# A change to a kernel

A Trainium2 kernel in raw Bass. Each change is traced through the code before it is run; then its result is given, and at the end why.

## The inputs

From the reference program:

~~~python
kernel_name = 'mk_xattn_ffn_d2_seqx_r4_6bf1f6'
~~~

The reference program's inputs, by name, type and shape:

~~~text
x: float32 [16, 128, 512]
ctx_2048: float32 [16, 128, 512]
L0_xattn_Wi: float32 [1536, 16]
L0_xattn_bi: float32 [16]
L0_xattn_Wf: float32 [1536, 16]
L0_xattn_bf: float32 [16]
L0_xattn_ln_scale: float32 [512]
L0_ffn_rms_weight: float32 [512]
L0_ffn_router_w: float32 [512, 8]
L0_ffn_w_gate: float32 [8, 512, 256]
L0_ffn_w_up: float32 [8, 512, 256]
L0_ffn_w_down: float32 [8, 256, 512]
L0_ffn_sw_gate: float32 [512, 256]
L0_ffn_sw_up: float32 [512, 256]
L0_ffn_sw_down: float32 [256, 512]
L1_xattn_q_w: float32 [512, 2048]
L1_xattn_q_b: float32 [2048]
L1_xattn_k_w: float32 [512, 2048]
L1_xattn_k_b: float32 [2048]
L1_xattn_v_w: float32 [512, 2048]
L1_xattn_v_b: float32 [2048]
L1_xattn_ki_w: float32 [512, 2048]
L1_xattn_ki_b: float32 [2048]
L1_xattn_vi_w: float32 [512, 2048]
L1_xattn_vi_b: float32 [2048]
L1_xattn_o_w: float32 [2048, 512]
L1_xattn_o_b: float32 [512]
L1_xattn_nq_s: float32 [2048]
L1_xattn_nkt_s: float32 [2048]
L1_xattn_nki_s: float32 [2048]
L1_ffn_weight: float32 [512, 512]
L1_ffn_bias: float32 [512]
~~~

## The kernel

This version passes the check below. Parts that the changes do not touch are left out, as marked.

~~~python
from contextlib import ExitStack
import numpy as np
import concourse.bass as bass
from concourse import mybir
F32 = mybir.dt.float32
F32R = mybir.dt.float32r
BF16 = mybir.dt.bfloat16
U32 = mybir.dt.uint32
ALU = mybir.AluOpType
ACT = mybir.ActivationFunctionType
AX = mybir.AxisListType.X
P = 128
B, S, D = 16, 128, 512
T = B * S
C = D // P
GB = 4
G = B // GB
N = GB * S
H0, DH0 = 16, 32
E, F = 8, 256
FC = F // P
TILES = 2 * T // P + E - 1
# ... lines 23 to 25 left out
FIRST = 1
class Own:
    def __init__(self, eng, sem):
        self.eng, self.sem, self.base, self.done, self.i, self.per = eng, sem, 0, 0, 0, 0
# ... lines 30 to 38 left out
class Phase:
# ... lines 40 to 49 left out
    def sb(self, name, shape, dt=F32):
        return self.stack.enter_context(self.nc.sbuf_tensor(f"{self.name}_{name}", shape, dt))
    def sem(self, name):
        self.sems.append(self.nc.alloc_semaphore(name=f"{self.name}_{name}"))
        return self.sems[-1]
    def hold(self, eng, sem):
        eng.sem_inc(sem, 1)
    def block(self):
        return self.stack.enter_context(self.nc.Block())
# ... lines 59 to 66 left out
        self.nc, self.K = nc, K
# ... lines 68 to 88 left out
        block = ph.block()
        @block.gpsimd
        def _(pool):
            nc.gpsimd.memset(K.ident[:], 0.0).then_inc(blank, 1)
            nc.gpsimd.memset(K.eps5[:], 1e-5)
            nc.gpsimd.memset(K.eps6[:], 1e-6)
            nc.gpsimd.memset(K.ones[:], 1.0).then_inc(blank, 1)
            pool.wait_ge(blank, 2)
            nc.gpsimd.affine_select(out=K.ident[:], in_=K.ident[:], compare_op=ALU.not_equal, fill=1.0,
                                    base=0, pattern=[[-1, P]], channel_multiplier=1).then_inc(made, 1)
            pool.wait_ge(made, 1)
# ... lines 100 to 103 left out
        sb, sem = ph.sb, ph.sem
# ... lines 105 to 108 left out
        bias = sb("bias", [64, 1])
# ... lines 110 to 119 left out
        loaded_w, loaded_ctx = sem("loaded_w"), sem("loaded_ctx")
        masks, own_dve, own_act, own_pool = sem("masks"), sem("own_dve"), sem("own_act"), sem("own_pool")
        wsum, xn_done = sem("wsum"), sem("xn_done")
        turned, xT_done, cT_done = sem("turned"), sem("xT_done"), sem("cT_done")
# ... lines 124 to 127 left out
        held_act = sem("held_act")
        block = ph.block()
        ps = K.ps
# ... lines 131 to 146 left out
        def _(pool):
            own = Own(pool, own_pool)
            nc.gpsimd.memset(w_gate[:], 0.0)
            nc.gpsimd.memset(bias[:], 0.0).then_inc(masks, 1)
            nc.gpsimd.memset(keep[:], 1.0)
            own(nc.gpsimd.memset(pen[:], 0.0))
            nc.gpsimd.memset(keep[:, :, 0:1], 0.0)
            nc.gpsimd.memset(pen[:, :, 0:1], -FAR).then_inc(masks, 1)
            pool.wait_ge(masks, 2)
# ... lines 156 to 163 left out
            def body(g, first):
                for c in range(C):
                    act.wait_ge(turned, FIRST + g * (2 * C) + c + 1)
                    ph.hold(act, held_act)
                    nc.scalar.activation(M.ctxT[:, c, bass.ds(g * N, N)], ps[:, c, :], ACT.Copy).then_inc(cT_done, 1)
                if not first:
                    softplus()
                    act.wait_ge(logf_done, g)
                act.wait_ge(fmin_done, g + 1)
                own(nc.scalar.activation(f_abs[32:64, :], ps[32:64, 6, :], ACT.Abs, bias=bias[32:64, :]))
# ... lines 174 to 214 left out
            def body(g, first):
                for c in range(C):
                    dve.wait_ge(turned, FIRST + g * (2 * C) + C + c + 1)
                    nc.vector.tensor_copy(M.xnT[:, c, bass.ds(g * N, N)], ps[:, 4 + c % 2, :]).then_inc(xT_done, 1)
                normalise(1 if first else within(nc, (g + 1) & (G - 1), G - 1))
                if not first:
                    decays(g - 1)
                dve.wait_ge(gates_done, g + 1)
                own(nc.vector.tensor_scalar(irow[:], ps[0:32, 6, :], bias[0:32, :], None, ALU.add))
                nc.vector.tensor_scalar(f_min[32:64, :], ps[32:64, 6, :], bias[32:64, :], 0.0, ALU.add, ALU.min
                                        ).then_inc(fmin_done, 1)
# ... lines 226 to 268 left out
def heads(nc, K, M, ctx_dram, ln_scale, blank_dram):
    PER = H0
    PAIRS = PER // 2
    RING = 4
    with Phase(nc, "heads") as ph:
        sb, sem = ph.sb, ph.sem
# ... lines 275 to 291 left out
        loaded_w, loaded_ctx, masks, pick_done = sem("loaded_w"), sem("loaded_ctx"), sem("masks"), sem("pick_done")
        own_dve, own_pool, ctx1_done, kT_done, qz_done = sem("own_dve"), sem("own_pool"), sem("ctx1_done"), sem("kT_done"), sem("qz_done")
        qk, gb, arg_done, dec_done, c_done, pv, h_done = (
            sem("qk"), sem("gb"), sem("arg_done"), sem("dec_done"), sem("c_done"), sem("pv"), sem("h_done"))
# ... lines 296 to 298 left out
        held_act, held_pool, held_pe, held_sp, held_dve = (
            sem("held_act"), sem("held_pool"), sem("held_pe"), sem("held_sp"), sem("held_dve"))
        def after(g, n):
            if n < PER:
                return g, n
            return ((g + 1) % G if isinstance(g, int) else within(nc, (g + 1) & (G - 1), G - 1)), n - PER
# ... lines 305 to 309 left out
        block = ph.block()
        ps = K.ps
# ... lines 312 to 333 left out
        def _(pool):
# ... lines 335 to 350 left out
            def values(g, count):
                pool.wait_ge(loaded_ctx, (count + 1) * 16)
                ph.hold(pool, held_pool)
                nc.gpsimd.tensor_copy(ctx1[:, bass.ds(half(g), 1), :, :, 0:DH0].rearrange("p a b h e -> p (a b h) e"),
                                      ctx[:].rearrange("p b (h e) -> p (b h) e", e=DH0)).then_inc(ctx1_done, 1)
            pool.wait_ge(loaded_w, 16)
            values(0, 0)
# ... lines 358 to 368 stand in the diff
                                        small[:, 5].unsqueeze(2).broadcast_to([P, GB * H0, DH0]),
                                        ALU.mult).then_inc(norm_done, 1)
                pool.wait_ge(norm_done, FIRST + g)
                ph.hold(pool, held_pool)
                out = sq[:].rearrange("p (b h) e -> p b (h e)", b=GB)
                own(nc.gpsimd.tensor_tensor(out, out, lnb[:].unsqueeze(1).broadcast_to([P, GB, D]), ALU.mult))
# ... lines 375 to 378 left out
        def _(act):
            act.wait_ge(masks, 1)
            act.wait_ge(qz_blank, 1)
            nc.scalar.activation(pick[:], ident2[:], ACT.Copy).then_inc(pick_done, 1)
            def keys(g, c):
                nc.scalar.activation(kT[:, c, :], M.ctxT[:, c, bass.ds(g * N, N)], ACT.Copy).then_inc(kT_done, 1)
            def query(g, h):
                c, j = divmod(h, 4)
                r = slice(32 * j, 32 * j + 32)
                nc.scalar.activation(qz[r, c % 2, j, :], M.xnT[r, c, bass.ds(g * N, N)], ACT.Copy).then_inc(qz_done, 1)
# ... lines 389 to 409 left out
            def square(g):
# ... lines 411 to 417 left out
            def body(g, first):
# ... lines 419 to 491 left out
            def body(g, first):
                for n in range(PER):
                    argument(g, n + 2)
                    decayed(g, n + 1, first)
                    if not first:
                        for at, step in ((2, divisor), (3, mean), (10, variance), (13, factor)):
                            if n == at:
                                step(g - 1)
# ... lines 500 to 537 left out
        def _(pe):
# ... lines 539 to 561 left out
            def outputs(g, n, first):
# ... lines 563 to 567 left out
                for b in range(GB):
                    at = (b * 2 + n % 2) * (DH0 + 1)
# ... lines 570 to 572 left out
                ins.then_inc(pv, 1)
            def body(g, first):
                for n in range(PER):
                    maxima(g, n + 2, first)
                    if n % 2 == 0:
                        scores(g, n + 2, first)
                    outputs(g, n, first)
# ... lines 580 to 585 left out
def mlstm(nc, K, ctx_dram, Wi, bi, Wf, bf, ln_scale, blank_dram):
    with Phase(nc, "mlstm") as ph:
        M = Gates()
        M.xcT = ph.sb("xcT", [P, 2, C, T])
        M.xnT, M.ctxT = M.xcT[:, 0], M.xcT[:, 1]
        M.nat = ph.sb("nat", [P, 2, G, GB, H0])
# ... lines 592 to 735 stand in the diff
        idx = sb("idx", [P, B, 8], U32)
        pos = sb("pos", [P, B, 2])
        row = sb("row", [P, B])
        chosen = sb("chosen", [P, 2, B, E])
        both = sb("both", [P, B, E])
        number = sb("number", [P, B, E])
        tile_number = sb("tile_number", [P, TILES + 1, E])
        tile_size = sb("tile_size", [P, E, B])
        before = sb("before", [P, P])
# ... lines 745 to 748 left out
        full = sb("full", [P, E, B])
        tiles = sb("tiles", [P, E])
        tiles_incl = sb("tiles_incl", [P, E])
        base = sb("base", [P, E])
        place = sb("place", [P, B, E])
        at = sb("at", [P, 2, B])
# ... lines 755 to 761 stand in the diff
        def _(pool):
            iota = lambda t, pattern: nc.gpsimd.iota(t[:], pattern=pattern, base=0, channel_multiplier=0,
                                                     allow_small_or_imprecise_dtypes=True)
            iota(number, [[0, B], [1, E]])
            iota(tile_number, [[1, TILES + 1], [0, E]])
            iota(tile_size, [[0, E], [P, B]])
            nc.gpsimd.memset(keep[:], 1.0).then_inc(blank, 1)
            nc.gpsimd.affine_select(out=before[:], in_=K.ones[:], compare_op=ALU.is_ge, fill=0.0, base=-1,
                                    pattern=[[1, P]], channel_multiplier=-1)
            pool.wait_ge(blank, 1)
            nc.gpsimd.memset(keep[:, :, 0:1], 0.0).then_inc(numbered, 1)
        @block.scalar
# ... lines 774 to 779 stand in the diff
            wide = lambda v: v.unsqueeze(2).broadcast_to([P, B, E])
            own(nc.vector.tensor_reduce(row[:], logits[:], AX, ALU.max))
            nc.vector.tensor_tensor(logits[:], logits[:], wide(row[:]), ALU.subtract).then_inc(shifted, 1)
            dve.wait_ge(exped, 1)
            own(nc.vector.tensor_reduce(row[:], logits[:], AX, ALU.add))
# ... lines 785 to 797 left out
            nc.vector.tensor_tensor(both[:], chosen[:, 0], chosen[:, 1], ALU.add).then_inc(both_done, 1)
# ... lines 799 to 825 left out
            own(nc.vector.tensor_copy(R.expert[:], whose[:]))
        @block.tensor
        def _(pe):
            pe.wait_ge(both_done, 1)
            pe.wait_ge(numbered, 1)
# ... lines 831 to 858 stand in the diff
                for j in range(2):
                    nc.gpsimd.indirect_dma_start(
                        out=rows_dram, out_offset=bass.IndirectOffsetOnAxis(ap=R.slot[:, j, b:b + 1], axis=0),
                        in_=normal[:, b, :], in_offset=None).then_inc(sorted_rows, 16)
            for b in range(B):
                scatter(b)
# ... lines 865 to 874 stand in the diff
                    if u:
                        act.wait_ge(hid_done, 2 * u + f - 1)
                    nc.scalar.activation(gated[:, f, :], ps[:, 2 * f, :], ACT.Silu).then_inc(silu_done, 1)
                for f in range(FC):
                    act.wait_ge(hid_done, 2 * u + f + 1)
                    if u >= 2:
                        act.wait_ge(down, 4 * (u - 1))
                    nc.scalar.activation(hl[:, u % 2, f, :], hid[:, f, :], ACT.Copy).then_inc(hl_done, 1)
        @block.vector
        def _(dve):
            def add(u):
                for b in range(GB):
                    dve.wait_ge(down, 4 * u + b + 1)
# ... lines 888 to 894 stand in the diff
            for u in range(G):
                for f in range(FC):
# ... lines 897 to 899 left out
                    nc.vector.tensor_tensor(hid[:, f, :], gated[:, f, :], ps[:, 2 * f + 1, :],
                                            ALU.mult).then_inc(hid_done, 1)
                for f in range(FC):
                    dve.wait_ge(hl_done, 2 * u + f + 1)
                    dve.wait_ge(hid_done, 2 * u + f + 1)
                    nc.vector.tensor_tensor(ht[:, u % 2, f, :], hid[:, f, :], hl[:, u % 2, f, :].bitcast(F32),
                                            ALU.subtract).then_inc(ht_done, 1)
# ... lines 907 to 910 left out
        def _(pe):
            def up(u):
                cols = slice(u * N, (u + 1) * N)
# ... lines 914 to 942 left out
def routed_experts(nc, K, R, rows_dram, y_dram, rms, weights):
    GU, DN = C * 2 * F, FC * D
    ACT_CUTS, DVE_CUTS, POOL_CUTS = 3, 3, 2
    with Phase(nc, "routed") as ph:
        sb, sem = ph.sb, ph.sem
        raw = sb("raw", [P, 4, GU + DN])
        wl = sb("wl", [P, 2, GU + DN], F32R)
        wt = sb("wt", [P, 2, GU + DN], F32R)
        h = sb("h", [P, 2, D])
        wcol = sb("wcol", [P, C])
        lead = sb("lead", [P, 2, C, P], F32R)
        trail = sb("trail", [P, 2, C, P], F32R)
# ... lines 955 to 959 left out
        raw_loaded = [sem(f"raw_loaded{k}") for k in range(4)]
# ... lines 961 to 963 left out
        col_loaded, wl_done, wt_done, turned, lead_done, trail_done = (
            sem("col_loaded"), sem("wl_done"), sem("wt_done"), sem("turned"), sem("lead_done"), sem("trail_done"))
        gu, silu_done, hid_done, hid_turned, hl_done, ht_done, down, y_done = (
            sem("gu"), sem("silu_done"), sem("hid_done"), sem("hid_turned"), sem("hl_done"), sem("ht_done"),
            sem("down"), sem("y_done"))
        own_lead, held_pool, held_act, held_sp = sem("own_lead"), sem("held_pool"), sem("held_act"), sem("held_sp")
        block = ph.block()
        ps = K.ps
# ... lines 972 to 1203 left out
def combine(nc, K, R, y_dram):
    RING = 4
    with Phase(nc, "combine") as ph:
# ... lines 1207 to 1210 left out
        block = ph.block()
        @block.scalar
        def _(act):
            row_stats.root(act)
        @block.gpsimd
        def _(pool):
            for b in range(B):
                if b >= RING:
                    pool.wait_ge(acc_done, b - RING + 1)
                for j in range(2):
                    nc.gpsimd.indirect_dma_start(
                        out=y[:, b % RING, j, :], out_offset=None, in_=y_dram,
                        in_offset=bass.IndirectOffsetOnAxis(ap=R.slot[:, j, b:b + 1], axis=0)
                    ).then_inc(fetched[b % RING], 16)
        @block.vector
        def _(dve):
            for b in range(B):
# ... lines 1228 to 1234 left out
                nc.vector.scalar_tensor_tensor(xb, y[:, b % RING, 1, :], R.weight[:, 1, b:b + 1], xb, ALU.mult, ALU.add
                                               ).then_inc(acc_done, 1)
                if b:
                    row_stats.batch(b - 1)
# ... lines 1239 to 1245 stand in the diff
        raw = sb("raw", [P, C, W2])
        wl = sb("wl", [P, 2, C, W2], F32R)
        wt = sb("wt", [P, 2, C, W2], F32R)
        bias = sb("bias", [P, H1])
        head = sb("head", [P, 2, T])
        sq = sb("sq", [P, 2, N])
        total = sb("total", [P, T])
        raw_loaded, bias_loaded, wl_done, wt_done = sem("raw_loaded"), sem("bias_loaded"), sem("wl_done"), sem("wt_done")
        product, head_done, sq_done, acc_done, held = sem("product"), sem("head_done"), sem("sq_done"), sem("acc_done"), sem("held")
        stored = [sem("stored0"), sem("stored1")]
        sums, std_done, own_dve, blank = sem("sums"), sem("std_done"), sem("own_dve"), sem("blank")
# ... lines 1257 to 1262 stand in the diff
            def load(pair):
                sp.dma_start(raw[:], w_dram[:, bass.ds(pair * W2, W2)].rearrange("(c p) n -> p c n", p=P)
                             ).then_inc(raw_loaded, 16)
            load(0)
            sp.dma_start(bias[:], b_dram.rearrange("(h p) -> p h", p=P), allow_slow_non_contiguous=True).then_inc(bias_loaded, 16)
            for tile, rows, by_element in ahead:
                sp.dma_start(tile, rows, allow_slow_non_contiguous=by_element).then_inc(ahead_loaded, 16)
            with sp.Fori(0, H1 // 4) as i:
                for p in range(2):
                    sp.wait_ge(wt_done, (i * 2 + p + 1) * 2)
                    ph.hold(sp, held_sp)
                    load(within(nc, (i * 2 + p + 1) & (H1 // 2 - 1), H1 // 2 - 1))
            sp.wait_ge(raw_loaded, 16 * (H1 // 2 + 1))
            if ahead:
                sp.wait_ge(ahead_loaded, 16 * len(ahead))
# ... lines 1278 to 1280 left out
        def _(pool):
            def cut(pair, p):
# ... lines 1283 to 1293 left out
        def _(act):
# ... lines 1295 to 1300 left out
            with act.Fori(0, H1 // 4) as i:
                for n in range(UN):
# ... lines 1303 to 1308 left out
                    nc.scalar.activation(head[:, hh % 2, g * N:(g + 1) * N], ps[:, n % 8, :], ACT.Identity,
                                         bias=b).then_inc(head_done, 1)
# ... lines 1311 to 1323 left out
        def _(dve):
            for first in (acc_done,):
                dve.sem_inc(first, FIRST)
            def cut(pair, p):
                for k in range(2):
                    dve.wait_ge(wl_done, pair * 2 + k + 1)
                    nc.vector.tensor_tensor(halves(k)(wt[:, p]), halves(k)(raw[:]), halves(k)(wl[:, p]).bitcast(F32),
                                            ALU.subtract).then_inc(wt_done, 1)
            cut(0, 0)
            dve.wait_ge(blank, 1)
            with dve.Fori(0, H1 // 4) as i:
                for n in range(UN):
# ... lines 1336 to 1340 left out
                    if n % 8 == 1:
                        p = n // 8
                        dve.wait_ge(product, FIRST + i * UN + 8 * p)
                        cut(i * 2 + p + 1, 1 - p)
            dve.wait_ge(std_done, 1)
            Own(dve, own_dve)(nc.vector.reciprocal(rstd[:], rstd[:]))
        @block.tensor
# ... lines 1348 to 1353 stand in the diff
                    p = hh // 2
                    if n % 8 == 0:
                        pe.wait_ge(wt_done, (i * 2 + p + 1) * 2)
                    pe.wait_ge(sq_done, FIRST + i * UN + max(n - 7, 0))
                    w = slice((hh % 2) * P, (hh % 2 + 1) * P)
                    cols = slice(g * N, (g + 1) * N)
# ... lines 1360 to 1368 left out
def values(nc, K, lead, trail, w_dram, v_dram):
    with Phase(nc, "values") as ph:
        sb, sem = ph.sb, ph.sem
        raw = sb("raw", [P, C, N])
        wl = sb("wl", [P, 2, C, N], F32R)
        wt = sb("wt", [P, 2, C, N], F32R)
        out = sb("out", [P, 2, 4, GB, DH1])
        raw_loaded, wl_done, wt_done, held = sem("raw_loaded"), sem("wl_done"), sem("wt_done"), sem("held")
# ... lines 1377 to 1379 left out
        block = ph.block()
        ps = K.ps
# ... lines 1382 to 1406 left out
        def _(pool):
            def cut(quad, p):
                pool.wait_ge(raw_loaded, (quad + 1) * 16)
                pool.sem_inc(held, 1)
                for c in range(C):
                    nc.gpsimd.tensor_scalar(wl[:, p, c, :], raw[:, c, :], 1.0, None, ALU.mult).then_inc(wl_done, 1)
            with pool.Fori(0, QUADS // 2) as i:
                for p in range(2):
                    pool.wait_ge(product, FIRST + i * 2 * B + B * p)
                    cut(i * 2 + p + 1, 1 - p)
# ... lines 1417 to 1477 left out
    A = Weights()
    A.raw = ph.sb("raw", [P, H1, D])
    A.kcol, A.qcol, A.vbias = (ph.sb(n, [P, H1]) for n in ("kcol", "qcol", "vbias"))
    A.obias = ph.sb("obias", [P, D])
    A.loads = [(A.raw[:], o_w.rearrange("(h p) d -> p h d", p=P), False),
               (A.obias[:], o_b.partition_broadcast(P), False)]
    A.loads += [(t[:], d.rearrange("(h p) -> p h", p=P), True) for t, d in ((A.kcol, nk), (A.qcol, nq), (A.vbias, v_b))]
    return A
def attend(nc, K, A, q_dram, k_dram, v_dram, rq, rk):
    QUADS = H1 // 4
    IT = G * QUADS
    with Phase(nc, "attend") as ph:
        sb, sem = ph.sb, ph.sem
# ... lines 1491 to 1510 left out
        own_dve, row_done, held_sp, held_act = sem("own_dve"), sem("row_done"), sem("held_sp"), sem("held_act")
# ... lines 1512 to 1524 left out
        block = ph.block()
        ps = K.ps
# ... lines 1527 to 1555 left out
        def _(pool):
            with pool.Fori(0, G) as g:
                xg = K.x[:, bass.ds(g * GB, GB), :]
                nc.gpsimd.tensor_tensor(xg, xg, obias[:].unsqueeze(1).broadcast_to([P, GB, D]), ALU.add
                                        ).then_inc(bias_done, 1)
# ... lines 1561 to 1588 left out
            def body(it, par, first, last):
                for j in range(4):
                    if j == 0 and not first:
                        head(it - 1, 1 - par, 2)
                        head(it - 1, 1 - par, 3)
                    if j >= 2:
                        head(it, par, j - 2)
                    if j < 3:
                        softmax(it, j + 1)
                    elif not last:
                        softmax(it + 1, 0)
                    turned(it, j)
# ... lines 1601 to 1688 left out
        def _(pe):
# ... lines 1690 to 1738 left out
            def body(it, par, first, last):
# ... lines 1740 to 1749 left out
                mix(it, 3)
            score(0, 0)
# ... lines 1752 to 1760 stand in the diff
        tern = sb("tern", [P, C, D])
        ternT = sb("ternT", [P, C, D], F32R)
        bias = sb("bias", [P, D])
        rows = sb("rows", [P, 1])
        scale = sb("scale", [P, 1])
        edge = sb("edge", [P, 2])
        loaded, abs_done, sums, own_dve, tern_done, turned, copied = (
            sem("loaded"), sem("abs_done"), sem("sums"), sem("own_dve"), sem("tern_done"), sem("turned"), sem("copied"))
# ... lines 1769 to 1774 stand in the diff
            sp.dma_start(bias[:], b_dram.partition_broadcast(P)).then_inc(loaded, 16)
            with sp.Fori(0, G) as g:
                sp.wait_ge(y_done, (g + 1) * GB)
                at = bass.ds(g * GB, GB)
                sp.dma_start(out[at].rearrange("b s d -> s b d"), K.x[:, at, :]).then_inc(stored, 16)
            sp.wait_ge(stored, 16 * G)
# ... lines 1781 to 1786 stand in the diff
                                        ).then_inc(bias_done, 1)
        @block.scalar
        def _(act):
            act.wait_ge(loaded, 32)
            nc.scalar.activation(size[:], w[:], ACT.Abs, accum_out=rows[:]).then_inc(abs_done, 1)
            for c in range(C):
                act.wait_ge(turned, c + 1)
                nc.scalar.activation(ternT[:, c, :], ps[:, c, :], ACT.Copy).then_inc(copied, 1)
        @block.vector
        def _(dve):
# ... lines 1797 to 1805 left out
            with dve.Fori(0, G) as g:
                dve.wait_ge(bias_done, g + 1)
                for b in range(GB):
                    dve.wait_ge(product, g * GB + b + 1)
                    xb = K.x[:, bass.ds(g * GB + b, 1), :].rearrange("p a d -> p (a d)")
                    nc.vector.scalar_tensor_tensor(xb, ps[:, b, :], scale[:, 0:1], xb, ALU.mult, ALU.add
# ... lines 1812 to 1817 stand in the diff
            for c in range(C):
                for o in range(C):
                    ins = nc.tensor.transpose(ps[:, c, o * P:(o + 1) * P], tern[:, o, c * P:(c + 1) * P], K.ident[:])
                ins.then_inc(turned, 1)
            pe.wait_ge(copied, C)
# ... lines 1823 to 1835 left out
def operands(ph):
    return ph.sb("lead", [P, C, T], F32R), ph.sb("trail", [P, C, T], F32R)
def two_layers(nc, a, out, upto=99):
    q_dram = nc.dram_tensor("q_heads", [H1, P, T], F32).ap()
    k_dram = nc.dram_tensor("k_heads", [H1, P, T], F32).ap()
    v_dram = nc.dram_tensor("v_heads", [H1, S, B, DH1], F32).ap()
    rows_dram = nc.dram_tensor("sorted_rows", [(TILES + 1) * P, D], F32).ap()
    y_dram = nc.dram_tensor("sorted_y", [TILES * P, D], F32).ap()
    with ExitStack() as stack:
        kept = lambda name, shape: stack.enter_context(nc.sbuf_tensor(name, shape, F32))
        K = Kept()
        K.x = kept("x_kept", [P, B, D])
        K.ident, K.ones = kept("ident", [P, P]), kept("ones", [P, P])
        K.eps5, K.eps6 = kept("eps5", [P, 1]), kept("eps6", [P, 1])
        K.scrap = kept("scrap", [P, 1])
        rq, rk = kept("rq", [P, B]), kept("rk", [P, B])
        K.ps = stack.enter_context(nc.psum_tensor("banks", [P, 8, 512], F32))
        R = Routing()
        R.weight = kept("weight", [P, 2, B])
        R.slot = stack.enter_context(nc.sbuf_tensor("slot", [P, 2, B], U32))
        R.expert = stack.enter_context(nc.sbuf_tensor("expert", [P, TILES + 1], U32))
        K.stats, K.mv, K.rstd = kept("stats", [P, B, 6]), kept("mv", [P, B, 2]), kept("rstd", [P, B])
        setup(nc, K)
# ... lines 1859 to 1866 stand in the diff
              a["L0_xattn_ln_scale"], rows_dram)
        if upto > 1:
# ... lines 1869 to 1879 stand in the diff
        if upto > 2:
            with Phase(nc, "of_attend") as outer:
                A = attend_weights(outer, a["L1_xattn_o_w"], a["L1_xattn_o_b"], a["L1_xattn_vi_b"],
# ... lines 1883 to 1896 stand in the diff
            block = ph.block()
            @block.sync
            def _(sp):
                sp.dma_start(out.rearrange("b s d -> s b d"), K.x[:]).then_inc(stored, 16)
                sp.wait_ge(stored, 16)
# ... lines 1902 to 1918 left out
~~~

## The check

Each version is built for the chip and then run in the instruction-level simulator with its race detector on. The run must end, and the outputs must be finite and agree with the reference within bounds. A version can fail by a data race, a semaphore race, a deadlock, NaN or inf, wrong values, a read of memory that it has not written, or a refusal by the build. The simulator fills memory that was never written with NaN and refuses most reads of bytes that still belong to an earlier tile.

## Change 1, to the kernel above

~~~diff
--- before.py
+++ after.py
@@ -358,11 +358,11 @@
             values(1, 1)
             with pool.Fori(1, G) as g:
                 own.enter(g - 1, 1)
-                pool.wait_ge(pv, g * PER)
-                values(after(g, PER)[0], g + 1)
                 pool.wait_ge(mean_done, g)
                 ph.hold(pool, held_pool)
                 shift(nc.gpsimd, g - 1)
+                pool.wait_ge(pv, g * PER)
+                values(after(g, PER)[0], g + 1)
                 pool.wait_ge(fac_done, g)
                 ph.hold(pool, held_pool)
                 nc.gpsimd.tensor_tensor(sq[:], raw_heads(g - 1)[:, :, 0:DH0],
@@ -592,144 +592,146 @@
         M.g = ph.sb("g", [64, T], F32R)
         gates(nc, K, M, ctx_dram, Wi, bi, Wf, bf)
         heads(nc, K, M, ctx_dram, ln_scale, blank_dram)
-def turn(nc, K, name, lead, trail, ctx_dram=None, rms=None, logits=None, router=None, normal=None):
-    with Phase(nc, name) as ph:
-        sb, sem = ph.sb, ph.sem
-        norm = ctx_dram is None
-        stage = sb("stage", [P, 2, GB, D])
-        mv, scale = K.mv, (K.rstd if rms is None else sb("scale", [P, B]))
-        square = sb("square", [P, B])
-        loaded = [sem("loaded0"), sem("loaded1")]
-        staged, turned, lead_done, trail_done = sem("staged"), sem("turned"), sem("lead_done"), sem("trail_done")
-        ms_done, rms_done = sem("ms_done"), sem("rms_done")
-        plain_done, logit_mm, logit_done = sem("plain_done"), sem("logit_mm"), sem("logit_done")
-        loaded_w, own_dve, held, held_act = sem("loaded_w"), sem("own_dve"), sem("held"), sem("held_act")
+def turn(nc, K, ph, block, stage, lead, trail, ctx_dram=None, rms=None, logits=None, router=None, normal=None):
+    sb, sem = ph.sb, ph.sem
+    norm = ctx_dram is None
+    mv, scale = K.mv, (K.rstd if rms is None else sb("scale", [P, B]))
+    square = sb("square", [P, B])
+    loaded = [sem("turn_loaded0"), sem("turn_loaded1")]
+    staged, turned, lead_done, trail_done = sem("turn_staged"), sem("turn_turned"), sem("turn_lead_done"), sem("turn_trail_done")
+    ms_done, rms_done = sem("turn_ms_done"), sem("turn_rms_done")
+    plain_done, logit_mm, logit_done = sem("turn_plain_done"), sem("turn_logit_mm"), sem("turn_logit_done")
+    loaded_w, own_dve, held, held_act = sem("turn_loaded_w"), sem("turn_own_dve"), sem("turn_held"), sem("turn_held_act")
+    if rms is not None:
+        copied = [sem("turn_copied0"), sem("turn_copied1")]
+        wcol = sb("wcol", [P, C])
+        rw = sb("rw", [P, C, E])
+        plain = sb("plain", [P, 2, C, N])
+    BANKS = 2 * C
+    ps = K.ps
+    @block.sync
+    def _(sp):
         if rms is not None:
-            copied = [sem("copied0"), sem("copied1")]
-            wcol = sb("wcol", [P, C])
-            rw = sb("rw", [P, C, E])
-            plain = sb("plain", [P, 2, C, N])
-        BANKS = 2 * C
-        block = ph.block()
-        ps = K.ps
-        @block.sync
-        def _(sp):
+            sp.dma_start(wcol[:], rms.rearrange("(c p) -> p c", p=P), allow_slow_non_contiguous=True).then_inc(loaded_w, 16)
+            sp.dma_start(rw[:], router.rearrange("(c p) e -> p c e", p=P)).then_inc(loaded_w, 16)
+            with sp.Fori(0, G // 2) as i:
+                for q in range(2):
+                    sp.wait_ge(staged, i * 2 + q + 1)
+                    sp.dma_start(normal[:, bass.ds((i * 2 + q) * GB, GB), :], stage[:, q]).then_inc(copied[q], 16)
+            for q in range(2):
+                sp.wait_ge(copied[q], FIRST + G // 2 * 16)
+        if not norm:
+            for q in range(2):
+                sp.dma_start(stage[:, q], ctx_dram[q * GB:(q + 1) * GB].rearrange("b s d -> s b d")
+                             ).then_inc(loaded[q], 16)
+            for q in range(2):
+                sp.wait_ge(turned, (q + 1) * C)
+                sp.dma_start(stage[:, q], ctx_dram[(2 + q) * GB:(3 + q) * GB].rearrange("b s d -> s b d")
+                             ).then_inc(loaded[q], 16)
+    @block.vector
+    def _(dve):
+        dve.sem_inc(trail_done, BANKS)
+        for first in () if rms is None else copied:
+            dve.sem_inc(first, FIRST)
+        own = Own(dve, own_dve)
+        if rms is not None:
+            own(nc.vector.tensor_tensor(square[:], mv[:, :, 1], K.rstd[:], ALU.mult))
+            nc.vector.tensor_tensor(square[:], square[:], K.rstd[:], ALU.mult).then_inc(ms_done, 1)
+            dve.wait_ge(rms_done, 1)
+            own(nc.vector.reciprocal(square[:], square[:]))
+            own(nc.vector.tensor_tensor(scale[:], K.rstd[:], square[:], ALU.mult))
+        if rms is not None:
+            dve.wait_ge(loaded_w, 32)
+        def stage_rows(i, q):
             if rms is not None:
-                sp.dma_start(wcol[:], rms.rearrange("(c p) -> p c", p=P), allow_slow_non_contiguous=True).then_inc(loaded_w, 16)
-                sp.dma_start(rw[:], router.rearrange("(c p) e -> p c e", p=P)).then_inc(loaded_w, 16)
-                with sp.Fori(0, G // 2) as i:
-                    for q in range(2):
-                        sp.wait_ge(staged, i * 2 + q + 1)
-                        sp.dma_start(normal[:, bass.ds((i * 2 + q) * GB, GB), :], stage[:, q]).then_inc(copied[q], 16)
+                dve.wait_ge(copied[q], FIRST + i * 16)
+            if not (isinstance(i, int) and i == 0):
+                dve.wait_ge(turned, (i - 1) * (2 * C) + (q + 1) * C)
+            for b in range(GB):
+                g4 = (i * 2 + q) * GB + b
+                ins = nc.vector.tensor_scalar(
+                    stage[:, q, b, :], K.x[:, bass.ds(g4, 1), :].rearrange("p a d -> p (a d)"),
+                    mv[:, bass.ds(g4, 1), 0:1].rearrange("p a d -> p (a d)"), scale[:, bass.ds(g4, 1)],
+                    ALU.subtract, ALU.mult)
+            ins.then_inc(staged, 1)
+        def body(i, more):
+            for q in range(2):
+                cols = bass.ds((i * 2 + q) * N, N)
+                for c in range(C):
+                    dve.wait_ge(lead_done, i * (2 * C) + q * C + c + 1)
+                    src = ps[:, c + 4 * q, :] if rms is None else plain[:, q, c, :]
+                    nc.vector.tensor_tensor(trail[:, c, cols], src, lead[:, c, cols].bitcast(F32),
+                                            ALU.subtract).then_inc(trail_done, 1)
+                if norm and more:
+                    stage_rows(i + 1, q)
+        if norm:
+            stage_rows(0, 0)
+            stage_rows(0, 1)
+        with dve.Fori(0, G // 2 - 1) as i:
+            body(i, True)
+        body(G // 2 - 1, False)
+    @block.scalar
+    def _(act):
+        act.sem_inc(logit_done, 2)
+        if rms is not None:
+            act.wait_ge(ms_done, 1)
+            nc.scalar.activation(square[:], square[:], ACT.Sqrt, bias=K.eps6[:, 0:1]).then_inc(rms_done, 1)
+            act.wait_ge(loaded_w, 32)
+        with act.Fori(0, G // 2) as i:
+            for q in range(2):
+                cols = bass.ds((i * 2 + q) * N, N)
+                for c in range(C):
+                    act.wait_ge(turned, i * (2 * C) + q * C + c + 1)
+                    if rms is None:
+                        ph.hold(act, held_act)
+                        nc.scalar.activation(lead[:, c, cols], ps[:, c + 4 * q, :], ACT.Copy).then_inc(lead_done, 1)
+                    else:
+                        act.wait_ge(logit_mm, i * 2 + q + 1)
+                        act.wait_ge(trail_done, i * BANKS + q * C + c + 1)
+                        nc.scalar.activation(plain[:, q, c, :], ps[:, c + 4 * q, :], ACT.Identity,
+                                             scale=wcol[:, c:c + 1]).then_inc(plain_done, 1)
+                        act.wait_ge(plain_done, i * (2 * C) + q * C + c + 1)
+                        ph.hold(act, held_act)
+                        nc.scalar.activation(lead[:, c, cols], plain[:, q, c, :], ACT.Copy).then_inc(lead_done, 1)
+            if rms is not None:
                 for q in range(2):
-                    sp.wait_ge(copied[q], FIRST + G // 2 * 16)
-            if not norm:
+                    act.wait_ge(logit_mm, 2 + i * 2 + q + 1)
+                    ph.hold(act, held_act)
+                    nc.scalar.activation(logits[:, bass.ds((i * 2 + q) * GB, GB), :],
+                                         ps[:, 4 * q, 0:GB * E].rearrange("p (b e) -> p b e", b=GB),
+                                         ACT.Identity).then_inc(logit_done, 1)
+    @block.tensor
+    def _(pe):
+        pe.sem_inc(logit_mm, 2)
+        with pe.Fori(0, G // 2) as i:
+            for q in range(2):
+                if norm:
+                    pe.wait_ge(staged, i * 2 + q + 1)
+                else:
+                    pe.wait_ge(loaded[q], i * 16 + 16)
+                if rms is not None:
+                    pe.wait_ge(logit_done, i * 2 + q + 1)
+                for c in range(C):
+                    pe.wait_ge(trail_done, i * BANKS + q * C + c + 1)
+                    for b in range(GB):
+                        ins = nc.tensor.transpose(ps[:, c + 4 * q, b * S:(b + 1) * S],
+                                                  stage[:, q, b, c * P:(c + 1) * P], K.ident[:])
+                    ins.then_inc(turned, 1)
+            if rms is not None:
                 for q in range(2):
-                    sp.dma_start(stage[:, q], ctx_dram[q * GB:(q + 1) * GB].rearrange("b s d -> s b d")
-                                 ).then_inc(loaded[q], 16)
-                for q in range(2):
-                    sp.wait_ge(turned, (q + 1) * C)
-                    sp.dma_start(stage[:, q], ctx_dram[(2 + q) * GB:(3 + q) * GB].rearrange("b s d -> s b d")
-                                 ).then_inc(loaded[q], 16)
-        @block.vector
-        def _(dve):
-            dve.sem_inc(trail_done, BANKS)
-            for first in () if rms is None else copied:
-                dve.sem_inc(first, FIRST)
-            own = Own(dve, own_dve)
-            if rms is not None:
-                own(nc.vector.tensor_tensor(square[:], mv[:, :, 1], K.rstd[:], ALU.mult))
-                nc.vector.tensor_tensor(square[:], square[:], K.rstd[:], ALU.mult).then_inc(ms_done, 1)
-                dve.wait_ge(rms_done, 1)
-                own(nc.vector.reciprocal(square[:], square[:]))
-                own(nc.vector.tensor_tensor(scale[:], K.rstd[:], square[:], ALU.mult))
-            if rms is not None:
-                dve.wait_ge(loaded_w, 32)
-            def stage_rows(i, q):
-                if rms is not None:
-                    dve.wait_ge(copied[q], FIRST + i * 16)
-                if not (isinstance(i, int) and i == 0):
-                    dve.wait_ge(turned, (i - 1) * (2 * C) + (q + 1) * C)
-                for b in range(GB):
-                    g4 = (i * 2 + q) * GB + b
-                    ins = nc.vector.tensor_scalar(
-                        stage[:, q, b, :], K.x[:, bass.ds(g4, 1), :].rearrange("p a d -> p (a d)"),
-                        mv[:, bass.ds(g4, 1), 0:1].rearrange("p a d -> p (a d)"), scale[:, bass.ds(g4, 1)],
-                        ALU.subtract, ALU.mult)
-                ins.then_inc(staged, 1)
-            def body(i, more):
-                for q in range(2):
-                    cols = bass.ds((i * 2 + q) * N, N)
-                    for c in range(C):
-                        dve.wait_ge(lead_done, i * (2 * C) + q * C + c + 1)
-                        src = ps[:, c + 4 * q, :] if rms is None else plain[:, q, c, :]
-                        nc.vector.tensor_tensor(trail[:, c, cols], src, lead[:, c, cols].bitcast(F32),
-                                                ALU.subtract).then_inc(trail_done, 1)
-                    if norm and more:
-                        stage_rows(i + 1, q)
-            if norm:
-                stage_rows(0, 0)
-                stage_rows(0, 1)
-            with dve.Fori(0, G // 2 - 1) as i:
-                body(i, True)
-            body(G // 2 - 1, False)
-        @block.scalar
-        def _(act):
-            act.sem_inc(logit_done, 2)
-            if rms is not None:
-                act.wait_ge(ms_done, 1)
-                nc.scalar.activation(square[:], square[:], ACT.Sqrt, bias=K.eps6[:, 0:1]).then_inc(rms_done, 1)
-                act.wait_ge(loaded_w, 32)
-            with act.Fori(0, G // 2) as i:
-                for q in range(2):
-                    cols = bass.ds((i * 2 + q) * N, N)
-                    for c in range(C):
-                        act.wait_ge(turned, i * (2 * C) + q * C + c + 1)
-                        if rms is None:
-                            ph.hold(act, held_act)
-                            nc.scalar.activation(lead[:, c, cols], ps[:, c + 4 * q, :], ACT.Copy).then_inc(lead_done, 1)
-                        else:
-                            act.wait_ge(logit_mm, i * 2 + q + 1)
-                            act.wait_ge(trail_done, i * BANKS + q * C + c + 1)
-                            nc.scalar.activation(plain[:, q, c, :], ps[:, c + 4 * q, :], ACT.Identity,
-                                                 scale=wcol[:, c:c + 1]).then_inc(plain_done, 1)
-                            act.wait_ge(plain_done, i * (2 * C) + q * C + c + 1)
-                            ph.hold(act, held_act)
-                            nc.scalar.activation(lead[:, c, cols], plain[:, q, c, :], ACT.Copy).then_inc(lead_done, 1)
-                if rms is not None:
-                    for q in range(2):
-                        act.wait_ge(logit_mm, 2 + i * 2 + q + 1)
-                        ph.hold(act, held_act)
-                        nc.scalar.activation(logits[:, bass.ds((i * 2 + q) * GB, GB), :],
-                                             ps[:, 4 * q, 0:GB * E].rearrange("p (b e) -> p b e", b=GB),
-                                             ACT.Identity).then_inc(logit_done, 1)
-        @block.tensor
-        def _(pe):
-            pe.sem_inc(logit_mm, 2)
-            with pe.Fori(0, G // 2) as i:
-                for q in range(2):
-                    if norm:
-                        pe.wait_ge(staged, i * 2 + q + 1)
-                    else:
-                        pe.wait_ge(loaded[q], i * 16 + 16)
-                    if rms is not None:
-                        pe.wait_ge(logit_done, i * 2 + q + 1)
-                    for c in range(C):
-                        pe.wait_ge(trail_done, i * BANKS + q * C + c + 1)
-                        for b in range(GB):
-                            ins = nc.tensor.transpose(ps[:, c + 4 * q, b * S:(b + 1) * S],
-                                                      stage[:, q, b, c * P:(c + 1) * P], K.ident[:])
-                        ins.then_inc(turned, 1)
-                if rms is not None:
-                    for q in range(2):
-                        pe.wait_ge(plain_done, i * (2 * C) + (q + 1) * C)
-                        pe.wait_ge(loaded_w, 32)
-                        for b in range(GB):
-                            for c in range(C):
-                                ins = nc.tensor.matmul(ps[:, 4 * q, b * E:(b + 1) * E], plain[:, q, c, b * S:(b + 1) * S],
-                                                       rw[:, c, :], start=(c == 0), stop=(c == C - 1))
-                        ins.then_inc(logit_mm, 1)
-def choose(nc, K, R, logits):
+                    pe.wait_ge(plain_done, i * (2 * C) + (q + 1) * C)
+                    pe.wait_ge(loaded_w, 32)
+                    for b in range(GB):
+                        for c in range(C):
+                            ins = nc.tensor.matmul(ps[:, 4 * q, b * E:(b + 1) * E], plain[:, q, c, b * S:(b + 1) * S],
+                                                   rw[:, c, :], start=(c == 0), stop=(c == C - 1))
+                    ins.then_inc(logit_mm, 1)
+    def all_turned(eng):
+        eng.wait_ge(trail_done, BANKS + G * C)
+        if rms is not None:
+            eng.wait_ge(logit_done, 2 + G)
+    return all_turned
+def choose(nc, K, R, logits, raw, wl):
     with Phase(nc, "choose") as ph:
         sb, sem = ph.sb, ph.sem
         top = sb("top", [P, B, 8])
@@ -755,7 +757,7 @@
         passed = sb("passed", [P, TILES + 1, E])
         whose = sb("whose", [P, TILES + 1])
         own_dve, shifted, exped, numbered, blank = sem("own_dve"), sem("shifted"), sem("exped"), sem("numbered"), sem("blank")
-        both_done, counted = sem("both_done"), sem("counted")
+        both_done, counted, cut = sem("both_done"), sem("counted"), sem("cut")
         block = ph.block()
         ps = K.ps
         @block.gpsimd
@@ -774,6 +776,8 @@
         def _(act):
             act.wait_ge(shifted, 1)
             nc.scalar.activation(logits[:], logits[:], ACT.Exp).then_inc(exped, 1)
+            nc.scalar.activation(wl[:], raw[:], ACT.Copy).then_inc(cut, 1)
+            act.wait_ge(cut, 1)
         @block.vector
         def _(dve):
             own = Own(dve, own_dve)
@@ -831,28 +835,30 @@
             flat = both[:].rearrange("p b e -> p (b e)")
             nc.tensor.matmul(ps[:, 0, 0:B * E], before[:], flat, start=True, stop=True)
             nc.tensor.matmul(ps[:, 1, 0:B * E], K.ones[:], flat, start=True, stop=True).then_inc(counted, 1)
-def shared_expert(nc, K, R, lead, trail, normal, rows_dram, weights):
-    CH = (2 * C * F + FC * D) // 512
+SHARED = 2 * C * F + FC * D
+def shared_weights(nc, ph, block, raw, weights):
+    loaded = ph.sem("shared_loaded")
+    @block.sync
+    def _(sp):
+        for w, at, n in zip(weights, (0, C * F, 2 * C * F), (C * F, C * F, FC * D)):
+            sp.dma_start(raw[:, at:at + n].rearrange("p (c f) -> p c f", f=w.shape[-1]),
+                         w.rearrange("(c p) f -> p c f", p=P)).then_inc(loaded, 16)
+        sp.wait_ge(loaded, 48)
+def shared_expert(nc, K, R, lead, trail, normal, rows_dram, raw, wl):
+    CH = SHARED // 512
     UP, DOWN = C * F, 2 * C * F
     with Phase(nc, "shared") as ph:
         sb, sem = ph.sb, ph.sem
-        raw = sb("raw", [P, CH * 512])
-        wl = sb("wl", [P, CH * 512], F32R)
         wt = sb("wt", [P, CH * 512], F32R)
         gated = sb("gated", [P, FC, N])
         hid = sb("hid", [P, FC, N])
         hl = sb("hl", [P, 2, FC, N], F32R)
         ht = sb("ht", [P, 2, FC, N], F32R)
-        raw_loaded, wl_done, wt_done, sorted_rows = sem("raw_loaded"), sem("wl_done"), sem("wt_done"), sem("sorted_rows")
+        wt_done, sorted_rows = sem("wt_done"), sem("sorted_rows")
         gu, silu_done, hid_done, hl_done, ht_done = sem("gu"), sem("silu_done"), sem("hid_done"), sem("hl_done"), sem("ht_done")
         down, acc_done = sem("down"), sem("acc_done")
         block = ph.block()
         ps = K.ps
-        @block.sync
-        def _(sp):
-            for w, at, n in zip(weights, (0, UP, DOWN), (UP, UP, FC * D)):
-                sp.dma_start(raw[:, at:at + n].rearrange("p (c f) -> p c f", f=w.shape[-1]),
-                             w.rearrange("(c p) f -> p c f", p=P)).then_inc(raw_loaded, 16)
         @block.gpsimd
         def _(pool):
             def scatter(b):
@@ -865,10 +871,6 @@
             pool.wait_ge(sorted_rows, 16 * 2 * B)
         @block.scalar
         def _(act):
-            act.wait_ge(raw_loaded, 48)
-            for k in range(CH):
-                cols = slice(k * 512, (k + 1) * 512)
-                nc.scalar.activation(wl[:, cols], raw[:, cols], ACT.Copy).then_inc(wl_done, 1)
             for u in range(G):
                 for f in range(FC):
                     act.wait_ge(gu, 2 * u + f + 1)
@@ -888,7 +890,6 @@
                     xb = K.x[:, u * GB + b, :]
                     nc.vector.tensor_tensor(xb, xb, ps[:, 4 + b, :], ALU.add).then_inc(acc_done, 1)
             for k in range(CH):
-                dve.wait_ge(wl_done, k + 1)
                 cols = slice(k * 512, (k + 1) * 512)
                 nc.vector.tensor_tensor(wt[:, cols], raw[:, cols], wl[:, cols].bitcast(F32), ALU.subtract
                                         ).then_inc(wt_done, 1)
@@ -1239,7 +1240,7 @@
             dve.wait_ge(acc_done, B)
             row_stats.batch(B - 1)
             row_stats.deviations(dve)
-def project(nc, K, name, lead, trail, w_dram, b_dram, out_dram, rstd, ahead=()):
+def project(nc, K, name, lead, trail, ctx_dram, w_dram, b_dram, out_dram, rstd, ahead=()):
     W2 = 2 * P
     with Phase(nc, name) as ph:
         sb, sem = ph.sb, ph.sem
@@ -1257,6 +1258,7 @@
         held_act, held_sp, ahead_loaded = sem("held_act"), sem("held_sp"), sem("ahead_loaded")
         block = ph.block()
         ps = K.ps
+        all_turned = turn(nc, K, ph, block, head[:].rearrange("p q (b d) -> p q b d", b=GB), lead, trail, ctx_dram)
         UN = 4 * G
         @block.sync
         def _(sp):
@@ -1348,6 +1350,7 @@
         def _(pe):
             for first in (product,):
                 pe.sem_inc(first, FIRST)
+            all_turned(pe)
             with pe.Fori(0, H1 // 4) as i:
                 for n in range(UN):
                     hh, g = divmod(n, G)
@@ -1752,9 +1755,11 @@
             blocks(pe, body)
             for b in range(GB):
                 output(IT - 1, 1, b)
-def ternary(nc, K, lead, trail, w_dram, b_dram, out):
+def ternary(nc, K, w_dram, b_dram, out):
     with Phase(nc, "ternary") as ph:
         sb, sem = ph.sb, ph.sem
+        lead, trail = operands(ph)
+        stage = sb("stage", [P, 2, GB, D])
         w = sb("w", [P, C, D])
         size = sb("size", [P, C, D])
         low = sb("low", [P, C, D])
@@ -1769,6 +1774,7 @@
         bias_done, product, y_done, stored = sem("bias_done"), sem("product"), sem("y_done"), sem("stored")
         block = ph.block()
         ps = K.ps
+        all_turned = turn(nc, K, ph, block, stage, lead, trail)
         @block.sync
         def _(sp):
             sp.dma_start(w[:], w_dram.rearrange("(c p) i -> p c i", p=P)).then_inc(loaded, 16)
@@ -1781,6 +1787,7 @@
         @block.gpsimd
         def _(pool):
             pool.wait_ge(loaded, 32)
+            all_turned(pool)
             with pool.Fori(0, G) as g:
                 xg = K.x[:, bass.ds(g * GB, GB), :]
                 nc.gpsimd.tensor_tensor(xg, xg, bias[:].unsqueeze(1).broadcast_to([P, GB, D]), ALU.add
@@ -1812,6 +1819,7 @@
                                                    ).then_inc(y_done, 1)
         @block.tensor
         def _(pe):
+            all_turned(pe)
             pe.wait_ge(abs_done, 1)
             nc.tensor.matmul(ps[:, 4, 0:1], K.ones[:], rows[:], start=True, stop=True).then_inc(sums, 1)
             pe.wait_ge(tern_done, 1)
@@ -1859,8 +1867,7 @@
         if upto > 1:
             with Phase(nc, "of_ctx") as ph:
                 lead, trail = operands(ph)
-                turn(nc, K, "turn_ctx", lead, trail, ctx_dram=a["ctx_2048"])
-                project(nc, K, "keys", lead, trail, a["L1_xattn_ki_w"], a["L1_xattn_ki_b"], k_dram, rk,
+                project(nc, K, "keys", lead, trail, a["ctx_2048"], a["L1_xattn_ki_w"], a["L1_xattn_ki_b"], k_dram, rk,
                         [(K.x[:], a["x"].rearrange("b s d -> s b d"), False)])
                 values(nc, K, lead, trail, a["L1_xattn_vi_w"], v_dram)
         mlstm(nc, K, a["ctx_2048"], a["L0_xattn_Wi"], a["L0_xattn_bi"], a["L0_xattn_Wf"], a["L0_xattn_bf"],
@@ -1869,11 +1876,14 @@
             with Phase(nc, "of_x1") as ph:
                 lead, trail = operands(ph)
                 normal, logits = ph.sb("normal", [P, B, D]), ph.sb("logits", [P, B, E])
-                turn(nc, K, "turn_x1", lead, trail, rms=a["L0_ffn_rms_weight"], logits=logits,
-                     router=a["L0_ffn_router_w"], normal=normal)
-                choose(nc, K, R, logits)
-                shared_expert(nc, K, R, lead, trail, normal, rows_dram,
-                              [a[f"L0_ffn_sw_{n}"] for n in ("gate", "up", "down")])
+                raw, wl = ph.sb("raw", [P, SHARED]), ph.sb("wl", [P, SHARED], F32R)
+                with Phase(nc, "turn_x1") as sub:
+                    block = sub.block()
+                    shared_weights(nc, sub, block, raw, [a[f"L0_ffn_sw_{n}"] for n in ("gate", "up", "down")])
+                    turn(nc, K, sub, block, sub.sb("stage", [P, 2, GB, D]), lead, trail, rms=a["L0_ffn_rms_weight"],
+                         logits=logits, router=a["L0_ffn_router_w"], normal=normal)
+                choose(nc, K, R, logits, raw, wl)
+                shared_expert(nc, K, R, lead, trail, normal, rows_dram, raw, wl)
             routed_experts(nc, K, R, rows_dram, y_dram, a["L0_ffn_rms_weight"],
                            [a[f"L0_ffn_w_{n}"] for n in ("gate", "up", "down")])
             combine(nc, K, R, y_dram)
@@ -1883,14 +1893,10 @@
                                    a["L1_xattn_nq_s"], a["L1_xattn_nki_s"])
                 with Phase(nc, "of_x2") as ph:
                     lead, trail = operands(ph)
-                    turn(nc, K, "turn_x2", lead, trail)
-                    project(nc, K, "queries", lead, trail, a["L1_xattn_q_w"], a["L1_xattn_q_b"], q_dram, rq, A.loads)
+                    project(nc, K, "queries", lead, trail, None, a["L1_xattn_q_w"], a["L1_xattn_q_b"], q_dram, rq, A.loads)
                 attend(nc, K, A, q_dram, k_dram, v_dram, rq, rk)
         if upto > 3:
-            with Phase(nc, "of_x3") as ph:
-                lead, trail = operands(ph)
-                turn(nc, K, "turn_x3", lead, trail)
-                ternary(nc, K, lead, trail, a["L1_ffn_weight"], a["L1_ffn_bias"], out)
+            ternary(nc, K, a["L1_ffn_weight"], a["L1_ffn_bias"], out)
             return
         with Phase(nc, "store") as ph:
             stored = ph.sem("stored")
~~~

### Trace

1. Hunks in order.
 - `heads`, Pool: `values(after(g, PER)[0], g + 1)` with its `pv` wait moves behind `shift`. Touches ctx1, `pv`, `mean_done`.
 - `turn`: takes `ph`, `block`, `stage`. Semaphores renamed `turn_*`. Returns `all_turned`.
 - `choose`: ACT copies raw to wl (3072 columns), new semaphore `cut`.
 - `shared_weights`: new, three DMAs into raw, `shared_loaded`.
 - `shared_expert`: loses the loads, the ACT cut, `raw_loaded` and `wl_done`.
 - `project`: calls `turn` with `head` as stage; PE calls `all_turned`.
 - `ternary`: own lead, trail and stage; calls `turn`; Pool and PE call `all_turned`.
 - Callers: the phases are merged, and raw and wl live in `of_x1`.

2. Pool reorder. Can Pool now hold back something that DVE needs for `mean_done`? At g=1 Pool waits `mean_done` 1. DVE issues `mean(g - 1)` in `body` g at n=3. By then PE needs ctx1 of group 1, filled by `values(1, 1)` before the loop. At g=2 group 2 was filled in trip 1. At g=3 group 3 was filled in trip 2; the last `values` wraps to group 0. So trip g fills g+1, and nothing in group g needs it. No cycle.

3. Does the late `pv` wait leave a write unordered? `values(g+1)` overwrites the half of group g-1 and still stands directly behind `pool.wait_ge(pv, g * PER)`. `shift(g-1)` loses that wait, but `mean_done` g comes from DVE after it averaged the heads of g-1, which are products of those same matmuls. The multiply into `sq` still waits `fac_done`. The body of `shift` is left out; its printed wait is the one on its data.

4. `turn` body, counts. `trail_done` starts at BANKS = 8 and gets G*C = 16, so it ends at 24. `all_turned` waits 8 + 16 = 24, which is reachable and exact. With rms, `logit_done` ends at 2 + 4 = 6, but there no one calls `all_turned`. The PE waits in trip 0 are 1..8, met by the preset. In trip 1 they are 9..16, met by the eight trails of trip 0. Unchanged and sound.

5. `head` as stage. `head` is [P, 2, 2048] and becomes [P, 2, 4, 512], the shape of the old stage. Who else touches it? The writer is DVE (queries) or a DMA (keys), and PE transposes it. Project's ACT then writes `head[:, hh % 2, ...]` from a bank of products. Those products come after `all_turned(pe)` and after all transposes; the Trainium skill's TensorE page says matmuls start and complete in program order. So every transpose has read `head` before ACT writes. The keys' second load of each half waits `turned` 4 and 8, and PE consumes it behind `loaded[q]` 32. All such loads land before trail 24.

6. PSUM in `project`. Could a first product write a bank still being read? The banks are read by ACT (lead) and DVE (trail). DVE waits `lead_done` before each trail, so 24 trails imply all ACT reads too. The products also read lead and trail, covered by the same value. ACT's project part follows its turn part on its own queue, and its bank reads need products. Closed by `all_turned(pe)`.

7. Deadlock in `project`. SP issues the ctx loads, waits `turned` 4 and 8, then loads project's raw. `turned` needs DVE trails and ACT leads, and neither engine's turn part waits on raw, wl or wt. DVE reaches `cut(0, 0)` after its last trail, and ACT makes the first cut of wl after its turn part, once raw has landed. PE waits for wt after 24 trails. No ring. In keys, `ahead` overwrites K.x, but that turn reads stage from DRAM only.

8. Names and allocation order. `turn` allocates only `square` when rms is None; the printed names in `project` and `ternary` include neither a second `square` nor any `turn_` semaphore. `scale` in `ternary` does not collide, since `turn` takes K.rstd. Tensors are now allocated after `ph.block()` and so are released before the block closes on the stack; nothing allocates in between. Each block now takes two functions for one engine, three different sets in `turn_x1`. Whether the builder appends them lies in no printed line; it stays a risk.

9. Weights in `of_x1`. raw is written by three DMAs; SP waits `loaded` 48 = 3*16 before its part of the block goes on. `choose` is the next phase with its own block, so its ACT read of raw comes after that. SHARED = 2048 + 1024 = 3072 = 6*512, and the three slices 0, 1024, 2048 fill it all. ACT's copy is SBUF to SBUF, fp32 to F32R, as the pieces were before. wl is written under that name before `shared_expert`; ACT waits `cut` 1, so the write is complete before its block ends. `cut` has one increment.

10. Removed waits in `shared_expert`. DVE's `wl_done` wait went with its producer; raw and wl are finished a phase earlier. ACT now begins with `gu`, which needs PE, which needs wt from DVE. DVE's six cuts depend on nothing in the block. The weight waits of PE are in lines left out; the printed cuts still increment `wt_done`.

11. `ternary`. Pool adds the bias into K.x, which DVE reads in `stage_rows`. Is that ordered? All four staged groups are transposed and trailed before 24, so `all_turned(pool)` closes it. PE writes `ps[:, 4, 0:1]` only after 24, when bank 4 has been read. ACT's Abs needs only w, and its later reads of `ps` wait ternary's own `turned`. DVE's turn part never waits on Pool or on ternary's PE part. The DVE update of K.x waits `bias_done`.

12. Space. `of_x1` in `turn_x1`: K.x 32, lead and trail 64, normal 32, raw and wl 24, stage and plain 32, which is 184 KiB plus a few KiB of small tensors, against about 208. `shared`: 152 + 36 = 188. `ternary`: 32 + 64 + 16 and about 44 gives some 156. These fit. `project` grows by 64 bytes only.

13. Weighing. No fault is met in the printed lines. The riskiest new access is ACT's write into `head` where the transposes read their stage; `all_turned(pe)` together with PE's program order closes it. What remains is the double registration of an engine in one block, which would show at once if unsupported. The forecast is that the version passes.

Verdict before the run: it passes the check (chance of passing: 80 in 100).

### Result

The version passed the check.

## Why change 1 passed

A near version failed with a data race:

~~~text
RaceCondition: Single-core race (core 0)
WRITE(x_kept) without proper synchronization with prior op READ(x_kept) which is DVE instruction #1623, but this WRITE is only synchronized with DVE instructions through #1622.
Prior Instruction I-10609 : DVE TensorScalarPtr out=[dt.float32@ternary_stage_set:[[4096, 128], [1, 512]]] in=[dt.float32@x_kept_set:[[8192, 128], [1, 512]], dt.float32@mv_set:[[32, 128], [1, 1]], dt.float32@rstd_set:[[16, 128], [1, 1]]] op0=AluOpType.subtract reverse0=False op1=AluOpType.mult reverse1=False apply_transpose=False is_tensor_scalar_addr=False is_scalar_tensor_tensor=False is_tensor_tensor_scan=False negate_second_output=False 
[cut]
~~~

From that version to this one:

~~~diff
--- before.py
+++ after.py
@@ -1788,4 +1788,5 @@
         def _(pool):
             pool.wait_ge(loaded, 32)
+            all_turned(pool)
             with pool.Fori(0, G) as g:
                 xg = K.x[:, bass.ds(g * GB, GB), :]
~~~

In `ternary`, `turn` now shares a block with the bias add. Both use K.x: `stage_rows` on DVE reads it, and Pool adds the bias into it in place. Before the change, `turn` sat in its own Phase with its own block, so the staging belonged to an earlier block. Now only a wait can order the two.

That wait is `all_turned(pool)`: `trail_done` must reach `BANKS + G * C` = 8 + 16 = 24. A trail needs its lead, the lead needs its transposes, and the transposes wait for `staged`. So 24 implies that all four groups have been read from K.x.

The near version lacks exactly this line. Its Pool waits only `loaded` 32, which says nothing about DVE. The message names the prior read, a DVE TensorScalarPtr from x_kept and mv into ternary_stage, which is a `stage_rows` instruction. The writing instruction is cut off in the message. The repair adds one wait, on Pool, and the only printed write to K.x on Pool in `ternary` is the add of `bias` into `xg`, so that add is the write. The message says it was synchronised only through #1622, one short of the read at #1623.

The deciding rule, that a write needs a wait covering the prior read on another engine, comes from the message and agrees with the skill's account of independent engines. The near version on a chip: not run.

The trace in hindsight. The forecast was right. Step 11 decided it: "Pool adds the bias into K.x, which DVE reads in `stage_rows`", closed by `all_turned(pool)`. Step 13 ranked the write into `head` as riskiest, though step 11 holds the pair that the near run shows.

Step 8 is false in "two functions for one engine, three different sets in `turn_x1`". That block gets one function from `shared_weights`, on sync, and four from `turn`; only sync is registered twice. Its doubt whether the builder accepts double registration is settled: the version built and ran.

Step 3 rested on the left-out bodies of `shift` and `mean`, and step 10 on PE's left-out waits for wt; the pass found no fault there.

To carry over. When two phases are merged into one block, list every tensor that the first part reads and the second part overwrites on another engine, and find for each the wait whose count covers the last read.
